# A change to a kernel

A Trainium2 kernel in raw Bass. Each change is traced through the code before it is run; then its result is given, and at the end why.

## The kernel

This version passes the check below. Parts that the changes do not touch are left out, as marked.

~~~python
from contextlib import ExitStack
import numpy as np
import concourse.bass as bass
from concourse import mybir
F32 = mybir.dt.float32
F32R = mybir.dt.float32r
BF16 = mybir.dt.bfloat16
ACT = mybir.ActivationFunctionType
ALU = mybir.AluOpType
AX = mybir.AxisListType
P = 128
D = 128
T = 256
TILES = T // P
BANK = 512
RING = 4
LN_EPS = 1e-5
MASKED = -1e30
class Seq:
    def __init__(self, number, parity, of):
        self.number, self.parity, self.of = number, parity, of
        self.first = isinstance(number, int) and number == 0
    def before(self):
        return Seq(self.number - 1, 1 - self.parity, self.of)
    def tiles(self, whole):
        return whole[:, bass.ds(self.number * TILES, TILES), :]
    def tile(self, whole, t):
        return whole[:, bass.ds(self.number * TILES + t, 1), :].rearrange("p a d -> p (a d)")
def pipeline(eng, n_seq, step, stages=3):
    def at(number):
        return Seq(number, number % 2, n_seq) if 0 <= number < n_seq else None
    for s in range(4):
        step(*(at(s - stage) for stage in range(stages)))
    with eng.Fori(0, (n_seq - 4) // 2) as k:
        for s in (4, 5):
            step(*(Seq(k * 2 + (s - stage), (s - stage) % 2, n_seq) for stage in range(stages)))
    for s in range(n_seq, n_seq + stages - 1):
        step(*(at(s - stage) for stage in range(stages)))
def lagging(i, lag, units, back, done):
    return (i - lag, back) if i >= lag else (i - lag + units, done)
class Count:
    def __init__(self, sem, order, front=(), done=(), last=()):
# ... lines 43 to 49 stand in the diff
        before = sum(len(self.events(s, of)) for s in range(self.ramp))
        return before - self.ramp * len(self.order) + self.order.index(event)
    def place(self, event, seq):
        step = seq.number + self.part[event]
        if isinstance(step, int):
            return sum(len(self.events(s, seq.of)) for s in range(step)) \
                + self.events(step, seq.of).index(event)
        return step * len(self.order) + self.steady(event, seq.of)
    def done(self, event, seq):
        return self.place(event, seq) + 1
    def slot(self, event, seq, slots):
        if isinstance(seq.number, int):
            return self.place(event, seq) % slots
        odd = (seq.parity + self.part[event]) % 2
        return (odd * len(self.order) + self.steady(event, seq.of)) % slots
class Ring:
    def __init__(self, banks, filled, drained, order, front=(), done=(), last=()):
        assert 2 * len(order) % len(banks) == 0
        self.banks = banks
        self.filled = Count(filled, order, front, done, last)
        self.drained = Count(drained, order, front, done, last)
    def bank(self, job, seq):
        return self.banks[self.filled.slot(job, seq, len(self.banks))]
    def wait_free(self, pe, job, seq):
        ring = len(self.banks)
        place = self.filled.place(job, seq)
        if not (isinstance(place, int) and place < ring):
            pe.wait_ge(self.drained.sem, place - (ring - 1))
    def wait_filled(self, eng, job, seq):
        eng.wait_ge(self.filled.sem, self.filled.done(job, seq))
    def wait_drained(self, eng, job, seq):
        eng.wait_ge(self.drained.sem, self.drained.done(job, seq))
def wait_apart(nc, eng, c, sem, value):
    eng.wait_ge(sem, value)
    nc.vector.tensor_copy(c["carrier"][:, 0:1], c["eps"][:, 0:1])
PRE_NORM = ["stats0", "stats1", "mv0", "mv1", "xn0", "xn1"]
POST_NORM = ["ystats0", "ystats1", "ymv0", "ymv1", "yn0"]
COPIED_NORM = POST_NORM + ["yn1"]
RSQRT = ["var", "rstd", "yvar", "yrstd"]
class Norm:
    def __init__(self, nc, ctx, prefix, vec, rst, c):
        def sb(name, shape):
            return ctx.enter_context(nc.sbuf_tensor(prefix + name, shape, F32))
        self.nc, self.vec, self.rst, self.c = nc, vec, rst, c
        self.stats = {"": sb("stats", [P, TILES, 6]), "y": sb("ystats", [P, TILES, 6])}
        self.mv = {"": sb("mv", [P, TILES, 2]), "y": sb("ymv", [P, TILES, 2])}
        self.var = {"": sb("var", [P, TILES]), "y": sb("yvar", [P, TILES])}
        self.rstd = {"": sb("rstd", [P, TILES]), "y": sb("yrstd", [P, TILES])}
        self.xn = sb("xn", [P, TILES, D])
        self.yn = sb("yn", [P, TILES, D])
    def rsqrt(self, pool, which, seq):
        nc, vec, rst = self.nc, self.vec, self.rst
        pool.wait_ge(vec.sem, vec.done(which + "mv1", seq))
        nc.gpsimd.tensor_tensor(self.var[which][:, :], self.mv[which][:, :, 1], self.c["eps"][:, 0:TILES],
                                ALU.add)\
            .then_inc(rst.sem, 1)
        pool.wait_ge(rst.sem, rst.done(which + "var", seq))
        nc.gpsimd.tensor_tensor(self.rstd[which][:, :], self.var[which][:, :],
                                self.c["minus_half"][:, 0:TILES], ALU.pow).then_inc(rst.sem, 1)
    def moments(self, dve, which, seq, tiles):
        nc, vec = self.nc, self.vec
        for t in range(TILES):
            nc.vector.bn_stats(self.stats[which][:, t], tiles[t]).then_inc(vec.sem, 1)
        wait_apart(nc, dve, self.c, vec.sem, vec.done(f"{which}stats{TILES - 1}", seq))
        for t in range(TILES):
            nc.vector.bn_aggr(self.mv[which][:, t], self.stats[which][:, t]).then_inc(vec.sem, 1)
    def scaled(self, which, t, out, tile):
        mv, rstd = self.mv[which], self.rstd[which]
        return self.nc.vector.tensor_scalar(out, tile, mv[:, t, 0:1], rstd[:, t:t + 1],
                                            ALU.subtract, ALU.mult)
    def pre(self, dve, seq, x, to_act):
        self.pre_moments(dve, seq, x)
        self.pre_scaled(dve, seq, x, to_act)
    def pre_moments(self, dve, seq, x):
        self.moments(dve, "", seq, [seq.tile(x, t) for t in range(TILES)])
    def pre_scaled(self, dve, seq, x, to_act, keep=None):
        dve.wait_ge(self.rst.sem, self.rst.done("rstd", seq))
        for t in range(TILES if keep is not None else 0):
            self.scaled("", t, seq.tile(keep, t), seq.tile(x, t))
        if not seq.first:
            to_act.wait_filled(dve, "xnT", seq.before())
        for t in range(TILES):
            self.scaled("", t, self.xn[:, t], seq.tile(x, t)).then_inc(self.vec.sem, 1)
# ... lines 133 to 135 left out
    def post_moments(self, dve, seq, ring, job):
        bank = ring.bank(job, seq)
        wait_apart(self.nc, dve, self.c, ring.filled.sem, ring.filled.done(job, seq))
        self.moments(dve, "y", seq, [bank[:, t * D:(t + 1) * D] for t in range(TILES)])
    def post_scaled(self, dve, seq, x, ring, job):
        nc, vec = self.nc, self.vec
        bank = ring.bank(job, seq)
        dve.wait_ge(self.rst.sem, self.rst.done("yrstd", seq))
        self.scaled("y", 0, self.yn[:, 0], bank[:, 0:D]).then_inc(vec.sem, 1)
        self.scaled("y", 1, self.yn[:, 1], bank[:, D:2 * D]).then_inc(ring.drained.sem, 1)
        dve.wait_ge(vec.sem, vec.done("yn0", seq))
        ring.wait_drained(dve, job, seq)
# ... lines 148 to 150 left out
    def post_copied_scaled(self, dve, seq, x, y):
        nc, vec = self.nc, self.vec
        dve.wait_ge(self.rst.sem, self.rst.done("yrstd", seq))
        for t in range(TILES):
            self.scaled("y", t, self.yn[:, t], y[:, t]).then_inc(vec.sem, 1)
        dve.wait_ge(vec.sem, vec.done("yn1", seq))
# ... lines 157 to 159 left out
ROWS = 32
BITS = 6
NT = 7
def token_attention(nc, n_seq, x, w, c):
    units = [f"{n}.{kind}" for n in range(GROUPS) for kind in ("i1a", "i1b", "i0")]
    turns = len(units)
    SHIFT, EXP, LAG, SLOTS, TANHS = 1, 2, 4, 6, 4
    VALUES, LATE_VALUES = {LAG + 3: "yT0", LAG + 6: "yT1"}, {LAG + 9 - turns: "yT2", LAG + 13 - turns: "yT3"}
    PROJECT = LAG + 2
    DIVIDE, BACK, OUT = LAG + 2, LAG + 4, LAG + 5
# ... lines 170 to 172 left out
    act_front = ["xnT", "right"]
    dve_front = [job for job in front_jobs if job not in act_front]
    act_order, dve_order = [], []
# ... lines 176 to 192 left out
    with ExitStack() as ctx:
        def sb(name, shape, dt=F32):
            return ctx.enter_context(nc.sbuf_tensor("t_" + name, shape, dt))
        def sem(name):
            return ctx.enter_context(nc.semaphore("t_" + name))
# ... lines 198 to 204 left out
        xnT = [sb(f"xnT{u}", [P, T]) for u in range(2)]
# ... lines 206 to 215 left out
        act_banks = [ctx.enter_context(nc.psum_tensor(f"t_act{i}", [P, BANK], F32)) for i in range(RING)]
        dve_banks = [ctx.enter_context(nc.psum_tensor(f"t_dve{i}", [P, BANK], F32)) for i in range(RING)]
        late_jobs = ["pT" + name for name in late(LAG)] + ["yT2", "yT3", "o0", "o1", "oT", "out"]
        to_act = Ring(act_banks, sem("act_filled"), sem("act_drained"), act_order, act_front, late_jobs)
        to_dve = Ring(dve_banks, sem("dve_filled"), sem("dve_drained"), dve_order, dve_front, late_jobs)
# ... lines 221 to 223 left out
        shifted = Count(sem("shifted"), in_turns(SHIFT), [], late(SHIFT))
        rounded = Count(sem("rounded"), dve_front, dve_front)
        split = Count(sem("split"), ["low"], ["low"])
        vec = Count(sem("vec"), PRE_NORM + COPIED_NORM, PRE_NORM, COPIED_NORM)
        rst = Count(sem("rst"), RSQRT, RSQRT[:2], RSQRT[2:])
        norm = Norm(nc, ctx, "t_", vec, rst, c)
# ... lines 230 to 438 left out
                nc.tensor.transpose(dve_banks[0][0:8, 0:TH], tw[:, 2, :], c["ident"][0:TH, 0:TH])\
# ... lines 440 to 560 left out
LAYERS, NH, HD = 2, 8, 64
INNER = NH * HD
WINDOW = 64
HID = 341
CHUNKS = [128, 128, 85]
# ... lines 566 to 568 left out
    tiles = n_seq * TILES
    with ExitStack() as ctx:
        def sb(name, shape):
            return ctx.enter_context(nc.sbuf_tensor("n_" + name, shape, F32))
        stats, mv = sb("stats", [P, tiles, 6]), sb("mv", [P, tiles, 2])
        var, rstd = sb("var", [P, tiles]), sb("rstd", [P, tiles])
        measured, added, inverted, written = (
            ctx.enter_context(nc.semaphore("n_" + name)) for name in ("measured", "added", "inverted", "written"))
        with nc.Block() as block:
            @block.vector
            def _(dve):
                for t in range(tiles):
                    nc.vector.bn_stats(stats[:, t], x[:, t]).then_inc(measured, 1)
                for t in range(tiles):
                    dve.wait_ge(measured, t + 1)
                    nc.vector.bn_aggr(mv[:, t], stats[:, t]).then_inc(measured, 1)
                for t in range(tiles):
                    if t % TILES == 0:
                        dve.wait_ge(inverted, t // TILES + 1)
                    nc.vector.tensor_scalar(z[:, t], x[:, t], mv[:, t, 0:1], rstd[:, t:t + 1],
                                            ALU.subtract, ALU.mult).then_inc(written, 1)
                dve.wait_ge(written, tiles)
            @block.gpsimd
            def _(pool):
                for t in range(0, tiles, TILES):
                    both = slice(t, t + TILES)
                    pool.wait_ge(measured, tiles + t + TILES)
                    nc.gpsimd.tensor_tensor(var[:, both], mv[:, both, 1], c["eps"][:, 0:TILES], ALU.add)\
                        .then_inc(added, 1)
                    pool.wait_ge(added, t // TILES + 1)
                    nc.gpsimd.tensor_tensor(rstd[:, both], var[:, both], c["minus_half"][:, 0:TILES],
                                            ALU.pow).then_inc(inverted, 1)
def window_attention(nc, n_seq, z, w, c, layer):
    entering, attending, leaving = ["zT"], ["KT", "QT", "S0", "S1", "P0", "Y0"], ["P1", "Y1", "yT0", "yT1", "out"]
# ... lines 603 to 607 left out
    SIDES, PAIRS, ONES = 2, NH // 2, HD + 1
    with ExitStack() as ctx:
        pre = f"w{layer}_"
        def sb(name, shape, dt=F32):
            return ctx.enter_context(nc.sbuf_tensor(pre + name, shape, dt))
        def sem(name):
            return ctx.enter_context(nc.semaphore(pre + name))
        def bank(name, banks):
            return ctx.enter_context(nc.psum_tensor(pre + name, [P, banks * BANK], F32))
        def ring(name, banks, order):
            return Ring(banks, sem(name + "_filled"), sem(name + "_drained"), order,
                        entering, attending, leaving)
# ... lines 620 to 622 left out
        hT = sb("hT", [P, T])
# ... lines 624 to 626 left out
        turned = {k: sb("turned" + k, [P, TILES, INNER]) for k in "KQ"}
# ... lines 628 to 634 left out
        bias = sb("bias", [P, TILES, SIDES, PAIRS])
# ... lines 636 to 651 left out
        setup, tables_done = sem("setup"), sem("tables_done")
        moved = [sem(f"moved{u}") for u in range(2)]
        def moves(seq):
            return 16 * seq.number + (32 - 16 * seq.parity)
# ... lines 656 to 660 left out
        with nc.Block() as block:
# ... lines 662 to 685 left out
                                            c["minus_half"][:, 0:TILES * NH], ALU.pow).then_inc(gps.sem, 1)
                def step(ahead, front, back, done):
                    for kind in "KQ" if front else "":
                        sin(kind, front)
                        power(kind, front)
                pipeline(pool, n_seq, step, 4)
            @block.sync
            def _(sp):
                def step(ahead, front, back, done):
                    if front:
                        short.wait_drained(sp, "V1", front)
                        u = front.parity
                        sp.dma_start(v_mid[u][0:HD, :, :], v[u][HD:P, 0, :, :]).then_inc(moved[u], 16)
                        sp.dma_start(v_mid[u][HD:P, :, :], v[u][0:HD, 1, :, :]).then_inc(moved[u], 16)
                pipeline(sp, n_seq, step, 4)
# ... lines 701 to 811 left out
            def _(act):
# ... lines 813 to 836 left out
                def exps(t, back):
# ... lines 838 to 842 left out
                    for side in range(SIDES):
                        for i in range(PAIRS):
                            h = t * NH + 2 * i + side
                            ins = nc.scalar.activation(
                                probs[:, t, side, i, :], scores[:, side, i, :], ACT.Exp,
                                bias=bias[:, t, side, i:i + 1], scale=inv["Q"][back.parity][:, h:h + 1])
# ... lines 849 to 878 left out
            def _(pe):
                def scores(t, back):
# ... lines 881 to 897 left out
                    ins.then_inc(of[job].filled.sem, 1)
                def projected(kind, front):
# ... lines 900 to 902 left out
                    at = "QKV".index(kind) * INNER
# ... lines 904 to 907 left out
                    ins.then_inc(of[kind].filled.sem, 1)
                def values_projected(t, front):
                    short.wait_free(pe, f"V{t}", front)
                    nc.tensor.matmul(short.bank(f"V{t}", front)[:, :], hT[:, t * P:(t + 1) * P],
                                     w["wqkv"][:, layer, 2 * INNER:3 * INNER], start=True, stop=True)\
                        .then_inc(short.filled.sem, 1)
                def transposed(job, seq, blocks):
# ... lines 915 to 917 left out
                        ins = nc.tensor.transpose(out[:, b * P:(b + 1) * P], block_, c["ident"][:, :])
                    ins.then_inc(of[job].filled.sem, 1)
# ... lines 920 to 925 left out
                def attended(t, done):
# ... lines 927 to 929 left out
                    if t:
                        pe.wait_ge(moved[u], moves(done))
# ... lines 932 to 944 left out
                    ins.then_inc(of[job].filled.sem, 1)
# ... lines 946 to 948 left out
                def step(ahead, front, back, done):
                    if front:
                        projected("K", front)
                    if back:
                        pe.wait_ge(turn.sem, turn.done("unit.K", back))
                        transposed("KT", back, [b for t in range(TILES) for b in columns(turned["K"][:, t, :])])
                        pe.wait_ge(turn.sem, turn.done("add.Q", back))
# ... lines 956 to 972 left out
                    if ahead:
                        pe.wait_ge(copied.sem, copied.done("z", ahead))
                        transposed("zT", ahead, [z_copy[:, t] for t in range(TILES)])
                    if back:
                        scores(1, back)
                        probs_transposed(0, back)
                    if done:
                        short.wait_free(pe, "out", done)
                        short.wait_drained(pe, "yT1", done)
                        for t in range(TILES):
                            for pair in range(PAIRS):
                                ins = nc.tensor.matmul(short.bank("out", done)[:, t * D:(t + 1) * D],
                                                       yT[:, pair, t * P:(t + 1) * P],
                                                       w["wo"][:, layer, pair, :],
                                                       start=pair == 0, stop=pair == PAIRS - 1)
                        ins.then_inc(short.filled.sem, 1)
# ... lines 989 to 1133 stand in the diff
        for layer in range(LAYERS):
            window_attention(nc, n_seq, z, w, c, layer)
            gated_mlp(nc, n_seq, x, z, w, c, layer)
LH, LD = 16, 64
def latent_attention(nc, n_seq, x, w, c):
    pairs = LH * LD // P
    units = ["0.0", "0.1", "1.0", "1.1", "1.2", "1.3", "0.2", "0.3", "1.4", "1.5", "1.6", "1.7"]
    turns = len(units) // 2
    DIVIDE, LAG, SLOTS = 1, 2, 6
    values_at, late_values_at = {4: "yT0", 5: "yT1"}, {1: "yT2", 2: "yT3"}
    last_unit = {"yT0": "1.1", "yT1": "1.3", "yT2": "1.5", "yT3": "1.7"}
    OUT = 3
    projected_at = {2: ["v0.0", "v1.0"], 3: ["v0.1", "v1.1"]}
    front_at = {1: ["xnT"], 2: ["latT"], 3: ["q0"], 4: ["k0", "q1", "k1"], 5: ["q2", "k2", "q3", "k3"]}
# ... lines 1148 to 1150 left out
    act_order, dve_order = [], []
    for i in range(turns):
        act_order += ["s" + name for name in twins(i)]
# ... lines 1154 to 1162 left out
    with ExitStack() as ctx:
        def sb(name, shape, dt=F32):
            return ctx.enter_context(nc.sbuf_tensor("l_" + name, shape, dt))
        def sem(name):
            return ctx.enter_context(nc.semaphore("l_" + name))
# ... lines 1168 to 1170 left out
        xnT = sb("xnT", [P, T])
# ... lines 1172 to 1178 left out
        act_banks = [ctx.enter_context(nc.psum_tensor(f"l_act{i}", [P, BANK], F32)) for i in range(6)]
        dve_banks = [ctx.enter_context(nc.psum_tensor(f"l_dve{i}", [P, BANK], F32)) for i in range(2)]
        to_act = Ring(act_banks, sem("act_filled"), sem("act_drained"), act_order, front_jobs,
                      late_values_at.values())
        to_dve = Ring(dve_banks, sem("dve_filled"), sem("dve_drained"), dve_order, [],
                      ["pT" + name for name in late_units] + ["out"])
        maxed = Count(sem("maxed"), units)
        turned = units[-2 * DIVIDE:] + units[:-2 * DIVIDE]
        inverted = Count(sem("inverted"), turned, [], units[-2 * DIVIDE:])
        divided = Count(sem("divided"), turned, [], units[-2 * DIVIDE:])
        vec = Count(sem("vec"), PRE_NORM + COPIED_NORM, PRE_NORM, COPIED_NORM)
        rst = Count(sem("rst"), RSQRT, RSQRT[:2], RSQRT[2:])
        norm = Norm(nc, ctx, "l_", vec, rst, c)
        with nc.Block() as block:
            @block.gpsimd
            def _(pool):
                def step(front, back, done):
                    for i in range(turns):
# ... lines 1197 to 1201 left out
                        for name in twins(j) if seq else []:
                            t, hs = unit(name)
                            at = units.index(name)
                            pool.wait_ge(inverted.sem, inverted.done(name, seq))
                            p = probs[:, at % SLOTS, :].rearrange("p (h j) -> p h j", h=len(hs))
                            nc.gpsimd.tensor_tensor(
                                p, p, sums[:, at, 0:len(hs)].unsqueeze(2)
                                .broadcast_to((P, len(hs), P * (t + 1))), ALU.mult).then_inc(divided.sem, 1)
                pipeline(pool, n_seq, step)
            @block.vector
            def _(dve):
                def step(front, back, done):
                    for i in range(turns):
# ... lines 1215 to 1224 left out
                        for name in twins(j) if seq else []:
                            at, heads = units.index(name), len(unit(name)[1])
# ... lines 1227 to 1248 left out
            def _(act):
                def exps(name, back):
                    t, hs = unit(name)
                    at, width = units.index(name), P * (t + 1)
# ... lines 1253 to 1258 left out
                    for s in range(len(hs)):
                        ins = nc.scalar.activation(
                            probs[:, at % SLOTS, s * width:(s + 1) * width],
                            bank[:, s * width:(s + 1) * width], ACT.Exp,
                            bias=neg_max[:, at, s:s + 1], accum_out=sums[:, at, s:s + 1])
# ... lines 1264 to 1397 left out
EXPERTS, EF = 8, 256
NOT_A_LOGIT, TAKEN = -3.0e38, 3.0e38
def experts_layer(nc, n_seq, x, w, c, out_dram, finished):
    turns = EXPERTS
    half = EXPERTS // 2
    LATE_SUM, SUM, XNT, ROUTER, ROUTE = 1, half + 1, 3, 4, 6
    act_order = [f"h{e}" for e in range(XNT + 1)] + ["xnT"] + [f"h{e}" for e in range(XNT + 1, EXPERTS)]
    late_outputs = ["y0.1", "y1.1"]
    dve_order = late_outputs + ["y0.0", "y1.0", "router"]
# ... lines 1407 to 1410 left out
    moments = PRE_NORM[:4]
    vec_order = moments + late_sums + PRE_NORM[4:] + COPIED_NORM + sums + places + mixes
    vec_front, vec_done = PRE_NORM + places + mixes, late_sums + COPIED_NORM
    with ExitStack() as ctx:
        def sb(name, shape, dt=F32):
            return ctx.enter_context(nc.sbuf_tensor("e_" + name, shape, dt))
        def sem(name):
            return ctx.enter_context(nc.semaphore("e_" + name))
        xnT = [sb(f"xnT{u}", [P, T]) for u in range(2)]
        hT = sb("hT", [P, 2, EF // P, T])
# ... lines 1421 to 1428 left out
        first = sb("first", [P, TILES, EXPERTS])
        weight = [sb(f"weight{u}", [P, TILES, EXPERTS]) for u in range(2)]
        acc = sb("acc", [P, TILES, D])
        act_banks = [ctx.enter_context(nc.psum_tensor(f"e_act{i}", [P, BANK], F32)) for i in range(3)]
        dve_banks = [ctx.enter_context(nc.psum_tensor(f"e_dve{i}", [P, BANK], F32)) for i in range(5)]
        to_act = Ring(act_banks, sem("act_filled"), sem("act_drained"), act_order, ["xnT"])
        to_dve = Ring(dve_banks, sem("dve_filled"), sem("dve_drained"), dve_order, ["router"], late_outputs)
        vec = Count(sem("vec"), vec_order, vec_front, vec_done)
        rst = Count(sem("rst"), RSQRT, RSQRT[:2], RSQRT[2:])
        lead_done = Count(sem("lead_done"), ["diff", "lead"], ["diff", "lead"])
        updated = Count(sem("updated"), ["x"], [], ["x"])
        norm = Norm(nc, ctx, "e_", vec, rst, c)
        setup = sem("setup")
        with nc.Block() as block:
            @block.gpsimd
            def _(pool):
                nc.gpsimd.memset(logits[:, :, EXPERTS:], NOT_A_LOGIT).then_inc(setup, 1)
                nc.gpsimd.memset(pair[:, :, 2:], NOT_A_LOGIT).then_inc(setup, 1)
                def step(front, back, done):
                    if front:
                        norm.rsqrt(pool, "", front)
                    if done:
                        norm.rsqrt(pool, "y", done)
                    if front:
                        pool.wait_ge(vec.sem, vec.done("best1", front))
                        nc.gpsimd.tensor_tensor(diff[:, :], best[:, :, 0], best[:, :, 1], ALU.subtract)\
                            .then_inc(lead_done.sem, 1)
                pipeline(pool, n_seq, step)
# ... lines 1457 to 1509 left out
                def step(front, back, done):
                    if front:
                        norm.pre_moments(dve, front, x)
                    if done:
                        add_outputs(1, done)
                    if front:
                        norm.pre_scaled(dve, front, x, to_act)
                    if done:
                        wait_apart(nc, dve, c, to_dve.drained.sem, to_dve.drained.done("y1.1", done))
                        norm.post_copied_moments(dve, done, acc)
                        norm.post_copied_scaled(dve, done, x, acc).then_inc(updated.sem, 1)
                    if back:
                        add_outputs(0, back)
                    if front:
                        choose(front)
                        mix(front)
                pipeline(dve, n_seq, step)
            @block.scalar
            def _(act):
                def step(front, back, done):
                    for i in range(turns):
# ... lines 1531 to 1535 left out
                        if front and i == XNT:
                            to_act.wait_filled(act, "xnT", front)
# ... lines 1538 to 1545 left out
            def _(pe):
                def hidden(e, back):
# ... lines 1548 to 1552 left out
                    ins.then_inc(to_act.filled.sem, 1)
                def output(e, seq):
                    to_act.wait_drained(pe, f"h{e}", seq)
                    for t in range(TILES):
# ... lines 1557 to 1564 left out
                        if e % half == half - 1:
                            ins.then_inc(to_dve.filled.sem, 1)
                def step(front, back, done):
                    for i in range(turns):
                        if back:
                            if i == 0:
                                to_act.wait_drained(pe, "xnT", back)
# ... lines 1572 to 1575 left out
                        if front and i == XNT:
                            to_act.wait_free(pe, "xnT", front)
                            for t in range(TILES):
                                pe.wait_ge(vec.sem, vec.done(f"xn{t}", front))
                                ins = nc.tensor.transpose(to_act.bank("xnT", front)[:, t * P:(t + 1) * P],
                                                          norm.xn[:, t], c["ident"][:, :])
                            ins.then_inc(to_act.filled.sem, 1)
                        if front and i == ROUTER:
                            to_act.wait_drained(pe, "xnT", front)
# ... lines 1585 to 1590 left out
                            ins.then_inc(to_dve.filled.sem, 1)
                pipeline(pe, n_seq, step)
            @block.sync
            def _(sp):
                with sp.Fori(0, n_seq) as s:
                    sp.wait_ge(updated.sem, s + 1)
                    sp.dma_start(out_dram[:, bass.ds(s * TILES, TILES), :], x[:, bass.ds(s * TILES, TILES), :])\
                        .then_inc(finished, 16)
                sp.wait_ge(finished, 16 * n_seq)
def load(nc, name, pairs):
    with nc.semaphore(name) as loaded, nc.Block() as block:
        @block.sync
        def _(sp):
            for out, source in pairs:
                sp.dma_start(out, source).then_inc(loaded, 16)
            sp.wait_ge(loaded, 16 * len(pairs))
def chip_constants(nc, ctx, d):
    def sb(name, shape, dt=F32):
        return ctx.enter_context(nc.sbuf_tensor(name, shape, dt))
    c = {
        "ident": sb("ident_sb", [P, P]),
        "ident_bf": sb("ident_bf", [P, P], BF16),
        "mask_rows": sb("mask_rows", [P, 4, P], BF16),
        "mask_cols": sb("mask_cols", [P, P], BF16),
        "mask_window": sb("mask_window", [P, SPAN], BF16),
        "pick": sb("pick_sb", [2 * LH, LH * P], F32R),
        "pick8": sb("pick8_sb", [2 * NH, NH * P], F32R),
# ... lines 1618 to 1624 stand in the diff
        def st(name, shape):
            return staging.enter_context(nc.sbuf_tensor(name, shape, F32))
        masks, window = st("masks_f32", [P, 2, P]), st("window_f32", [P, SPAN])
        pick, pick8 = st("pick_f32", [2 * LH, LH * P]), st("pick8_f32", [2 * NH, NH * P])
        ready = c["ready"] = ctx.enter_context(nc.semaphore("constants_ready"))
        load(nc, "constants_loaded", [
            (c["ident"][:, :], d["ident"]), (c["next"][:, :, :], d["next_mat"]),
            (masks[:, :, :], d["masks"]), (window[:, :], d["window_mat"]),
            (pick[:, :], d["pick"]), (pick8[:, :], d["pick8_mat"])])
        with nc.Block() as block:
            @block.vector
            def _(dve):
                for out, source in ((c["ident_bf"], c["ident"][:, :]),
                                    (c["mask_cols"], masks[:, 1]), (c["mask_window"], window[:, :]),
                                    (c["pick"], pick[:, :]), (c["pick8"], pick8[:, :])):
                    nc.vector.tensor_copy(out[:, :], source).then_inc(ready, 1)
                nc.vector.tensor_copy(c["mask_rows"][:, :, :],
                                      masks[:, 0].unsqueeze(1).broadcast_to((P, 4, P))).then_inc(ready, 1)
                nc.vector.memset(c["minus_half"][:, :], -0.5).then_inc(ready, 1)
                nc.vector.memset(c["eps"][:, :], LN_EPS).then_inc(ready, 1)
                nc.vector.memset(c["minus_one"][:, :], -1.0).then_inc(ready, 1)
                dve.wait_ge(ready, 9)
    return c
def token_phase(nc, n_seq, x, c, d):
    with ExitStack() as scope:
        def sb(name, shape, dt=F32):
            return scope.enter_context(nc.sbuf_tensor(name + "_sb", shape, dt))
# ... lines 1652 to 1666 left out
def ffn_phase(nc, n_seq, x, c, d):
    with ExitStack() as scope:
        def sb(name, shape, dt=F32):
            return scope.enter_context(nc.sbuf_tensor(name + "_sb", shape, dt))
# ... lines 1671 to 1674 left out
            "w1": sb("w1", [D, LAYERS, 2 * HID]),
            "w2": sb("w2", [P, LAYERS, 3, D]),
            "b1": sb("b1", [P, LAYERS, 2, 3]),
# ... lines 1678 to 1684 left out
        for layer in range(LAYERS):
# ... lines 1686 to 1693 left out
def latent_phase(nc, n_seq, x, c, d):
    with ExitStack() as scope:
        def sb(name, shape, dt=F32):
            return scope.enter_context(nc.sbuf_tensor(name + "_sb", shape, dt))
# ... lines 1698 to 1708 left out
def experts_phase(nc, n_seq, x, c, d, finished):
    with ExitStack() as scope:
        def sb(name, shape, dt=F32):
            return scope.enter_context(nc.sbuf_tensor(name + "_sb", shape, dt))
# ... lines 1713 to 1723 left out
def build(nc, n_seq, d, phases=(token_phase, ffn_phase, latent_phase)):
# ... lines 1725 to 1732 left out
def constants():
    f32 = np.float32
    row, col = np.arange(P)[:, None], np.arange(P)[None]
# ... lines 1736 to 1742 left out
    half = np.arange(0, HD, 2, dtype=f32)
# ... lines 1744 to 1781 left out
    w2 = np.zeros((P, LAYERS, 3, D), f32)
    b1 = np.zeros((P, LAYERS, 2, 3), f32)
    at = 0
    for n, rows in enumerate(CHUNKS):
# ... lines 1786 to 1810 left out
    n_seq = given["L0_attn_x"].shape[0]
# ... lines 1812 to 1818 left out
~~~

## The check

Each version is built for the chip and then run in the instruction-level simulator with its race detector on. The run must end, and the outputs must be finite and agree with the reference within bounds. A version can fail by a data race, a semaphore race, a deadlock, NaN or inf, wrong values, a read of memory that it has not written, or a refusal by the build. The simulator fills memory that was never written with NaN and refuses most reads of bytes that still belong to an earlier tile.

## Change 1, to the kernel above

~~~diff
--- before.py
+++ after.py
@@ -43,7 +43,7 @@
         self.sem, self.order = sem, list(order)
         assert len(set(self.order)) == len(self.order)
         self.part = {e: 0 if e in front else 2 if e in done else 3 if e in last else 1 for e in self.order}
-        self.ramp = 3 if last else 2
+        self.ramp = 3
     def events(self, step, of):
         return [e for e in self.order if 0 <= step - self.part[e] < of]
     def steady(self, event, of):
@@ -989,145 +989,193 @@
                     if back:
                         attended(0, back)
                 pipeline(pe, n_seq, step, 4)
+QUAD = 2 * TILES
+def quad(seq, whole):
+    return whole[:, bass.ds(seq.number * QUAD, QUAD), :]
 def gated_mlp(nc, n_seq, x, z, w, c, layer):
     last_layer = layer == LAYERS - 1
-    act_front, dve_front = ["xnT"], ["moved"]
-    act_order = ["g0", "g1", "g2"] + act_front
-    dve_order = dve_front + ["a0", "a1", "a2", "out"]
-    after = ["ystats0", "ystats1", "ymv0", "ymv1", "yn0", "yn1"] if last_layer else []
+    n_pairs = n_seq // 2
+    vec_order = ["mv"] + (["ymv"] if last_layer else []) + ["xn"] + (["yn"] if last_layer else [])
+    rst_order = ["var", "rstd"] + (["yvar", "yrstd", "x"] if last_layer else [])
+    leaving = ["ymv", "yn", "yvar", "yrstd", "x"]
+    gates, linears = [f"g{n}" for n in range(3)], [f"a{n}" for n in range(3)]
     with ExitStack() as ctx:
         pre = f"m{layer}_"
         def sb(name, shape, dt=F32):
             return ctx.enter_context(nc.sbuf_tensor(pre + name, shape, dt))
         def sem(name):
             return ctx.enter_context(nc.semaphore(pre + name))
-        h = sb("h", [P, TILES, D])
-        hT = [sb(f"hT{u}", [P, T]) for u in range(2)]
-        gate = sb("gate", [P, 3, T])
-        hidden = sb("hidden", [P, 3, T])
-        act_banks = [ctx.enter_context(nc.psum_tensor(f"{pre}act{i}", [P, BANK], F32)) for i in range(2)]
-        dve_banks = [ctx.enter_context(nc.psum_tensor(f"{pre}dve{i}", [P, BANK], F32)) for i in range(5)]
-        to_act = Ring(act_banks, sem("act_filled"), sem("act_drained"), act_order, act_front)
-        to_dve = Ring(dve_banks, sem("dve_filled"), sem("dve_drained"), dve_order, dve_front)
-        vec = Count(sem("vec"), after[:4] + PRE_NORM + after[4:], PRE_NORM, after)
-        rst = Count(sem("rst"), (RSQRT[2:] if last_layer else []) + RSQRT[:2], RSQRT[:2], RSQRT[2:])
-        own = Count(sem("own"), ["own"], ["own"])
-        norm = Norm(nc, ctx, pre, vec, rst, c)
+        def ring(name, banks, order, attending=()):
+            return Ring([ctx.enter_context(nc.psum_tensor(f"{pre}{name}{i}", [P, BANK], F32))
+                         for i in range(banks)],
+                        sem(name + "_filled"), sem(name + "_drained"), order, [], attending)
+        def count(name, order, attending=(), last=leaving):
+            return Count(sem(name), order, [], attending, last)
+        h = [sb(f"h{u}", [P, QUAD, D]) for u in range(2)]
+        stats, ystats = sb("stats", [P, QUAD, 6]), sb("ystats", [P, QUAD, 6])
+        mv, ymv = sb("mv", [P, QUAD, 2]), sb("ymv", [P, QUAD, 2])
+        var, yvar = sb("var", [P, QUAD]), sb("yvar", [P, QUAD])
+        rstd, yrstd = sb("rstd", [P, QUAD]), sb("yrstd", [P, QUAD])
+        xn, yn = sb("xn", [P, QUAD, D]), sb("yn", [P, QUAD, D])
+        hT = [sb(f"hT{u}", [P, BANK]) for u in range(2)]
+        gate = sb("gate", [P, 3, BANK])
+        hidden = sb("hidden", [P, 3, BANK])
+        gate_in = ring("g", 2, gates, gates)
+        linear_in = ring("a", 3, linears, linears)
+        turned = ring("x", 1, ["xnT"])
+        summed = ring("o", 2, ["out"], ["out"])
+        vec = count("vec", vec_order)
+        rst = count("rst", rst_order)
+        measured = count("measured", ["stats"] + (["ystats"] if last_layer else []), (), ["ystats"])
         setup = sem("setup")
+        shifted = [sem(f"shifted{u}") for u in range(2)]
+        def moves(seq):
+            return 32 * seq.number + (64 - 32 * seq.parity)
         with nc.Block() as block:
             @block.gpsimd
             def _(pool):
                 nc.gpsimd.memset(hidden[:, 2, :], 1.0).then_inc(setup, 1)
-                def step(front, back, done):
+                for u in range(2):
+                    nc.gpsimd.memset(h[u][0:1, :, D // 2:D], 0.0).then_inc(setup, 1)
+                def rsqrt(which, seq, spread, moments, out):
+                    pool.wait_ge(vec.sem, vec.done(which + "mv", seq))
+                    nc.gpsimd.tensor_tensor(spread[:, :], moments[:, :, 1], c["eps"][:, 0:QUAD], ALU.add)\
+                        .then_inc(rst.sem, 1)
+                    pool.wait_ge(rst.sem, rst.done(which + "var", seq))
+                    nc.gpsimd.tensor_tensor(out[:, :], spread[:, :], c["minus_half"][:, 0:QUAD], ALU.pow)\
+                        .then_inc(rst.sem, 1)
+                def step(ahead, front, back, done):
+                    if front:
+                        rsqrt("", front, var, mv, rstd)
                     if done and last_layer:
-                        norm.rsqrt(pool, "y", done)
-                    if front:
-                        norm.rsqrt(pool, "", front)
-                pipeline(pool, n_seq, step)
+                        rsqrt("y", done, yvar, ymv, yrstd)
+                        pool.wait_ge(vec.sem, vec.done("yn", done))
+                        nc.gpsimd.tensor_tensor(quad(done, x), quad(done, x), yn[:, :, :], ALU.add)\
+                            .then_inc(rst.sem, 1)
+                pipeline(pool, n_pairs, step, 4)
+            @block.sync
+            def _(sp):
+                sp.wait_ge(setup, 3)
+                def step(ahead, front, back, done):
+                    if ahead:
+                        u = ahead.parity
+                        if not (isinstance(ahead.number, int) and ahead.number < 2):
+                            sp.wait_ge(vec.sem, vec.done("xn", ahead.before().before()))
+                        half = slice(D // 2, D)
+                        whole = quad(ahead, z)
+                        sp.dma_start(h[u][:, :, 0:D // 2], whole[:, :, 0:D // 2]).then_inc(shifted[u], 16)
+                        sp.dma_start(h[u][1:P, :, half], whole[0:P - 1, :, half]).then_inc(shifted[u], 16)
+                        for s in range(2):
+                            ends = z[P - 1:P, bass.ds(ahead.number * QUAD + s * TILES, 1), half]
+                            sp.dma_start(h[u][0:1, s * TILES + 1:s * TILES + 2, half], ends)\
+                                .then_inc(shifted[u], 16)
+                pipeline(sp, n_pairs, step, 4)
             @block.vector
             def _(dve):
-                dve.wait_ge(setup, 1)
-                def step(front, back, done):
+                dve.wait_ge(setup, 3)
+                def moments(which, seq, tiles, groups, out):
+                    for t in range(QUAD):
+                        ins = nc.vector.bn_stats(groups[:, t], tiles[t])
+                    ins.then_inc(measured.sem, 1)
+                    wait_apart(nc, dve, c, measured.sem, measured.done(which + "stats", seq))
+                    for t in range(QUAD):
+                        ins = nc.vector.bn_aggr(out[:, t], groups[:, t])
+                    ins.then_inc(vec.sem, 1)
+                def scaled(which, seq, out, tiles, moments_, factor):
+                    dve.wait_ge(rst.sem, rst.done(which + "rstd", seq))
+                    for t in range(QUAD):
+                        ins = nc.vector.tensor_scalar(out[:, t], tiles[t], moments_[:, t, 0:1],
+                                                      factor[:, t:t + 1], ALU.subtract, ALU.mult)
+                    ins.then_inc(vec.sem, 1)
+                def gated(n, back):
+                    rows = CHUNKS[n]
+                    linear_in.wait_filled(dve, f"a{n}", back)
+                    gate_in.wait_drained(dve, f"g{n}", back)
+                    nc.vector.scalar_tensor_tensor(
+                        hidden[0:rows, n, :], linear_in.bank(f"a{n}", back)[0:rows, :],
+                        w["b1"][0:rows, layer, 0, n:n + 1], gate[0:rows, n, :], ALU.add, ALU.mult)\
+                        .then_inc(linear_in.drained.sem, 1)
+                def step(ahead, front, back, done):
+                    if front:
+                        u = front.parity
+                        wait_apart(nc, dve, c, shifted[u], moves(front))
+                        moments("", front, [h[u][:, t] for t in range(QUAD)], stats, mv)
                     if done and last_layer:
-                        wait_apart(nc, dve, c, to_dve.drained.sem, to_dve.drained.done("out", done))
-                        norm.moments(dve, "y", done, [done.tile(z, t) for t in range(TILES)])
+                        wait_apart(nc, dve, c, summed.drained.sem, summed.drained.done("out", done))
+                        moments("y", done, [quad(done, z)[:, t] for t in range(QUAD)], ystats, ymv)
+                    if back:
+                        gated(0, back)
                     if front:
                         if not front.first:
-                            dve.wait_ge(vec.sem, vec.done("xn1", front.before()))
-                        nc.vector.tensor_scalar(h[:, :, 0:D // 2], front.tiles(z)[:, :, 0:D // 2], 1.0, None,
-                                                ALU.mult).then_inc(own.sem, 1)
-                        to_dve.wait_filled(dve, "moved", front)
-                        nc.vector.tensor_copy(
-                            h[:, :, D // 2:D],
-                            to_dve.bank("moved", front)[:, 0:D].rearrange("p (a d) -> p a d", a=TILES))\
-                            .then_inc(to_dve.drained.sem, 1)
-                        dve.wait_ge(own.sem, own.done("own", front))
-                        wait_apart(nc, dve, c, to_dve.drained.sem, to_dve.drained.done("moved", front))
-                        norm.moments(dve, "", front, [h[:, t] for t in range(TILES)])
-                        dve.wait_ge(rst.sem, rst.done("rstd", front))
-                        if not front.first:
-                            to_act.wait_filled(dve, "xnT", front.before())
-                        for t in range(TILES):
-                            norm.scaled("", t, norm.xn[:, t], h[:, t]).then_inc(vec.sem, 1)
+                            turned.wait_filled(dve, "xnT", front.before())
+                        scaled("", front, xn, [h[u][:, t] for t in range(QUAD)], mv, rstd)
+                    if back:
+                        gated(1, back)
                     if done and last_layer:
-                        dve.wait_ge(rst.sem, rst.done("yrstd", done))
-                        for t in range(TILES):
-                            norm.scaled("y", t, norm.yn[:, t], done.tile(z, t)).then_inc(vec.sem, 1)
-                        dve.wait_ge(vec.sem, vec.done("yn1", done))
-                        nc.vector.tensor_tensor(done.tiles(x), done.tiles(x), norm.yn[:, :, :], ALU.add)
+                        if not done.first:
+                            dve.wait_ge(rst.sem, rst.done("x", done.before()))
+                        scaled("y", done, yn, [quad(done, z)[:, t] for t in range(QUAD)], ymv, yrstd)
                     if back:
-                        for n, rows in enumerate(CHUNKS):
-                            to_dve.wait_filled(dve, f"a{n}", back)
-                            to_act.wait_drained(dve, f"g{n}", back)
-                            nc.vector.scalar_tensor_tensor(
-                                hidden[0:rows, n, :], to_dve.bank(f"a{n}", back)[0:rows, 0:T],
-                                w["b1"][0:rows, layer, 0, n:n + 1], gate[0:rows, n, :], ALU.add, ALU.mult)\
-                                .then_inc(to_dve.drained.sem, 1)
-                        to_dve.wait_filled(dve, "out", back)
+                        gated(2, back)
+                        summed.wait_filled(dve, "out", back)
                         nc.vector.tensor_tensor(
-                            back.tiles(z), back.tiles(z),
-                            to_dve.bank("out", back)[:, 0:T].rearrange("p (a d) -> p a d", a=TILES),
-                            ALU.add).then_inc(to_dve.drained.sem, 1)
-                pipeline(dve, n_seq, step)
+                            quad(back, z), quad(back, z),
+                            summed.bank("out", back)[:, :].rearrange("p (a d) -> p a d", a=QUAD),
+                            ALU.add).then_inc(summed.drained.sem, 1)
+                pipeline(dve, n_pairs, step, 4)
             @block.scalar
             def _(act):
-                def step(front, back, done):
-                    if back:
-                        for n, rows in enumerate(CHUNKS):
-                            to_act.wait_filled(act, f"g{n}", back)
-                            nc.scalar.activation(gate[0:rows, n, :], to_act.bank(f"g{n}", back)[0:rows, 0:T],
-                                                 ACT.Gelu, bias=w["b1"][0:rows, layer, 1, n:n + 1])\
-                                .then_inc(to_act.drained.sem, 1)
-                    if front:
-                        to_act.wait_filled(act, "xnT", front)
-                        nc.scalar.activation(hT[front.parity][:, :], to_act.bank("xnT", front)[:, 0:T],
+                def gelu(n, back):
+                    rows = CHUNKS[n]
+                    gate_in.wait_filled(act, f"g{n}", back)
+                    nc.scalar.activation(gate[0:rows, n, :], gate_in.bank(f"g{n}", back)[0:rows, :],
+                                         ACT.Gelu, bias=w["b1"][0:rows, layer, 1, n:n + 1])\
+                        .then_inc(gate_in.drained.sem, 1)
+                def step(ahead, front, back, done):
+                    for n in range(3) if back else []:
+                        gelu(n, back)
+                    if front:
+                        turned.wait_filled(act, "xnT", front)
+                        nc.scalar.activation(hT[front.parity][:, :], turned.bank("xnT", front)[:, :],
                                              ACT.Identity, scale=w["ln_g"][:, layer:layer + 1],
                                              bias=w["ln_b"][:, layer:layer + 1])\
-                            .then_inc(to_act.drained.sem, 1)
-                pipeline(act, n_seq, step)
+                            .then_inc(turned.drained.sem, 1)
+                pipeline(act, n_pairs, step, 4)
             @block.tensor
             def _(pe):
-                def step(front, back, done):
-                    if front:
-                        to_dve.wait_free(pe, "moved", front)
-                        bank = to_dve.bank("moved", front)
-                        for t in range(TILES):
-                            out = bank[:, t * HD:(t + 1) * HD]
-                            own, ahead = front.tile(z, t)[:, HD:D], front.tile(z, 0)[:, HD:D]
-                            ins = nc.tensor.matmul(out, c["next"][:, 0, :], own, start=True, stop=t == 0)
-                            if t == 1:
-                                ins = nc.tensor.matmul(out, c["next"][:, 1, :], ahead,
-                                                       start=False, stop=True)
-                        ins.then_inc(to_dve.filled.sem, 1)
+                def products(chunks, back):
+                    out = summed.bank("out", back)
+                    linear_in.wait_drained(pe, f"a{chunks[-1]}", back)
+                    for n in chunks:
+                        rows = CHUNKS[n] + (n == len(CHUNKS) - 1)
+                        for t in range(QUAD):
+                            ins = nc.tensor.matmul(out[:, t * D:(t + 1) * D],
+                                                   hidden[0:rows, n, t * P:(t + 1) * P],
+                                                   w["w2"][0:rows, layer, n, :], start=n == 0 and t == 0,
+                                                   stop=n == len(CHUNKS) - 1 and t == QUAD - 1)
+                    return ins
+                def step(ahead, front, back, done):
                     if back:
-                        u, col = back.parity, 0
-                        to_act.wait_drained(pe, "xnT", back)
+                        turned.wait_drained(pe, "xnT", back)
                         for n, rows in enumerate(CHUNKS):
-                            for name, ring, at in (("g", to_act, HID), ("a", to_dve, 0)):
-                                ring.wait_free(pe, f"{name}{n}", back)
-                                nc.tensor.matmul(ring.bank(f"{name}{n}", back)[0:rows, 0:T],
-                                                 w["w1"][:, layer, at + col:at + col + rows], hT[u][:, :],
-                                                 start=True, stop=True).then_inc(ring.filled.sem, 1)
-                            col += rows
-                    if front:
-                        to_act.wait_free(pe, "xnT", front)
-                        for t in range(TILES):
-                            pe.wait_ge(vec.sem, vec.done(f"xn{t}", front))
-                            ins = nc.tensor.transpose(to_act.bank("xnT", front)[:, t * P:(t + 1) * P],
-                                                      norm.xn[:, t], c["ident"][:, :])
-                        ins.then_inc(to_act.filled.sem, 1)
+                            for name, ring_, at in (("g", gate_in, HID), ("a", linear_in, 0)):
+                                ring_.wait_free(pe, f"{name}{n}", back)
+                                col = at + sum(CHUNKS[:n])
+                                nc.tensor.matmul(ring_.bank(f"{name}{n}", back)[0:rows, :],
+                                                 w["w1"][:, layer, col:col + rows], hT[back.parity][:, :],
+                                                 start=True, stop=True).then_inc(ring_.filled.sem, 1)
+                    if front:
+                        turned.wait_free(pe, "xnT", front)
+                        pe.wait_ge(vec.sem, vec.done("xn", front))
+                        for t in range(QUAD):
+                            ins = nc.tensor.transpose(turned.bank("xnT", front)[:, t * P:(t + 1) * P],
+                                                      xn[:, t], c["ident"][:, :])
+                        ins.then_inc(turned.filled.sem, 1)
                     if back:
-                        to_dve.wait_free(pe, "out", back)
-                        to_dve.wait_drained(pe, "a2", back)
-                        for t in range(TILES):
-                            for n, rows in enumerate(CHUNKS):
-                                rows = rows + (n == len(CHUNKS) - 1)
-                                ins = nc.tensor.matmul(to_dve.bank("out", back)[:, t * D:(t + 1) * D],
-                                                       hidden[0:rows, n, t * P:(t + 1) * P],
-                                                       w["w2"][0:rows, layer, n, :],
-                                                       start=n == 0, stop=n == len(CHUNKS) - 1)
-                        ins.then_inc(to_dve.filled.sem, 1)
-                pipeline(pe, n_seq, step)
+                        summed.wait_free(pe, "out", back)
+                        products([0, 1], back)
+                        products([2], back).then_inc(summed.filled.sem, 1)
+                pipeline(pe, n_pairs, step, 4)
 def ffn_layers(nc, n_seq, x, w, c):
     with nc.sbuf_tensor("z", [P, n_seq * TILES, D], F32) as z:
         normalise(nc, n_seq, x, z, c)
@@ -1618,7 +1666,7 @@
         "next": sb("next_sb", [P, 2, P]),
         "minus_half": sb("minus_half", [P, 16]),
         "minus_one": sb("minus_one", [P, 16]),
-        "eps": sb("eps", [P, TILES]),
+        "eps": sb("eps", [P, 2 * TILES]),
         "carrier": sb("carrier", [P, 1]),
     }
     with ExitStack() as staging:
~~~

### Trace

1. Hunks in order.
 - `Count.ramp` becomes 3 for every `Count`.
 - `gated_mlp` works on pairs of sequences: `QUAD = 4` tiles, `n_pairs = n_seq // 2`, four stages (ahead, front, back, done).
 - Buffers: `h[2]`, `hT[2]`, `xn`, `yn`, `gate`, `hidden` at 512 columns. Rings: g 2 banks, a 3, x 1, o 2. Counts: `vec`, `rst`, `measured`. Semaphores: `setup`, `shifted[2]`.
 - SP loads and shifts z into `h` by DMA. Pool adds `yn` to `x`. DVE, ACT and PE steps are rewritten, with one accumulation group over the whole "out" bank.
 - `eps` grows to `[P, 4]`.

2. Does `ramp = 3` break counts elsewhere? `steady` gives events in steps 0..ramp-1, minus ramp*len, plus the index. Where the highest part is 2, step 2 already holds every event, so the third term adds len and subtracts len. For `turned` (part 1): ramp 2 gives 1-2 = -1, ramp 3 gives 2-3 = -1. The value is the same as long as step 2 is full, which needs more than 2 units; the pipeline's four opening steps assume that already.

3. Parts in the new counts. `count(name, order)` passes front `[]`, done `()`, last `leaving`, so `mv`, `xn`, `var`, `rstd` have part 1 and `ymv`, `yn`, `yvar`, `yrstd`, `x` have part 3. These match stages front=1, done=3. Gates, linears and "out" get part 2, which is back. `xnT` has part 1.
 DVE increments `vec` in a step as mv, ymv, xn, yn, exactly `vec_order`. Pool increments var, rstd, yvar, yrstd, x, exactly `rst_order`. `measured` is stats, ystats. In layer 0 the y entries are absent from both the orders and the code.

4. Ring arithmetic. The assertion 2*len % banks: 6%2, 6%3, 2%1, 2%2 are all 0. Gate place for pair n: step n+2, before = 3, 3-9 = -6, so 3(n+2)-6+idx = 3n+idx. Pair 0 g2 has place 2 and waits drained >= 1, which is g0. In the loop, odd pair, g1: slot (3-6+1)%2 = 0, and place 3n+1 is even for odd n. They agree. Banks total 8 of [P, 512] F32, one 2 KiB bank each: exactly PSUM's size.

5. Does the trip count cover every pair? With 8 pairs: steps 0..3, then two trips give 4,5,6,7, then 8,9,10. An odd number of pairs, 9 for example, would lose a step. `n_seq` comes from `given["L0_attn_x"].shape[0]`, which is not printed, and nor is any assertion. This stays a residual risk and no finding.

6. The shift itself. `h[u][1:P, :, half] <- whole[0:P-1, :, half]` moves each token down by one. Row 0: s=0 writes tile 1 from z row 127 tile 0; s=1 writes tile 3 from tile 2. Tiles 0 and 2 row 0 keep the memset zero, as a sequence start should. The other half is copied straight. Every byte of `h[u]` thus has a writer: the memsets reach SP and DVE through `wait_ge(setup, 3)`, all three increments being needed. The four DMAs write disjoint regions. Partitions are carried by dim 0 on both sides.

7. DMA semaphores. Four times 16 = 64 per pair and parity. `moves`: pair 0 gives 64, pair 1 gives 32+64-32 = 64, pair 2 gives 128, pair 3 gives 96+64-32 = 128. The Trainium skill's DMA page warns that two DMAs sharing a semaphore make intermediate values meaningless; here only the full total of all outstanding DMAs is waited for. Can pair n's DMAs add while pair n-2's wait is open? SP waits `vec.done("xn", ahead.before().before())`, and DVE issues that xn after its own wait on `shifted[u]`, so no. The same wait closes the overwrite of `h[u]`, since both `bn_stats` and the scaling read it before the last xn increment.

8. z. DMA reads of pair n end before DVE adds to pair n, because DVE waited `shifted` for n a step earlier. Quads at different numbers do not overlap. `moments("y", done...)` waits for out drained first.

9. Moments chain. Four `bn_stats`, only the last incrementing; DVE is strict FIFO, and the wait on the last plus the carrier copy stands before `bn_aggr`. `mv` reaches Pool through `vec`, and the scaling waits rstd, which Pool made after that. Overwriting `mv` at n+1 follows DVE's wait for rstd(n). `rstd` is rewritten after mv(n+1), later on DVE than the scaling that reads it. The eps slice 0:4 now lies within `[P, 4]`, filled by the whole memset.

10. `xn`: DVE waits xnT filled of the previous pair before overwriting. `yn`: it waits `rst.done("x", done.before())`, and Pool waits `yn` before its add. The Pool add has three SBUF F32 operands, legal there; no other engine touches `x` in this block. After the block, the latent phase reads `x`. The old last DVE add carried no increment, and its `yn` and the z memory were released before the next phase, so the block's end had to order it; what the end does for Pool is not printed.

11. PE group. `products([0, 1])` issues n=0 t=0 with start, then t=1,2,3 without. M is 128, so start clears the bits of all four quadrants of the bank; t=1..3 find clear bits and overwrite; n=1 and n=2 add. No other start touches this bank in between, since the other matmuls use other rings. Values are right. N is 512 for gates and linears, one bank. Chunk 2 uses 86 rows, row 85 being the ones from the memset, never overwritten since `gated` writes 0:85. The w1 columns are `at + sum(CHUNKS[:n])`, as before.

12. Reuse of `hidden`, `gate`, `hT`. DVE rewrites hidden[0] after a0(b+1) filled, and PE issues that matmul after out(b)'s products, completing in order. ACT rewrites gate[n] after g_n(b+1) filled, behind PE's wait for a2(b) drained. ACT rewrites hT of n+2 after xnT(n+2) filled, behind back n on PE. `gated` waits both a filled and g drained; only one operand is PSUM.

13. Deadlock, middle step. PE: back matmuls, where g2 needs ACT's g0; then xn(front); then products. DVE: moments front, moments done, gated 0 (already fed), xn (rstd from Pool, xnT of the previous pair), gated 1, yn, gated 2, out. Pool: rstd front, yrstd done, then yn. PE waits for xn before products, and DVE's xn comes before its wait for out. ACT runs the gelus, then xnT, with PE filling in that order. SP needs only xn of two pairs back. No cycle. The last steps hold only front, back or done and need nothing new.

14. Space. New buffers: h 4096, xn and yn 4096, hT 4096, gate and hidden 12288 bytes, about 24.5 KiB against about 11 KiB before. The total rests on unprinted sizes, so no sum is possible.

15. Weighing. No printed line yields a fault. The riskiest new access is SP's DMA overwriting `h[u]`, closed by `sp.wait_ge(vec.sem, vec.done("xn", ahead.before().before()))` together with `moves(front)`. Left over are the number of pairs, space, and the unprinted end of the block after Pool's add. The forecast is a pass.

Verdict before the run: it passes the check (chance of passing: 79 in 100).

### Result

The version failed with a data race.

~~~text
RaceCondition: Single-core race (core 0)
WRITE(carrier) without proper synchronization with prior op WRITE(carrier) which is DVE instruction #3761, but this WRITE is only synchronized with DVE instructions through #3760.
Prior Instruction I-10327 : DVE TensorCopy wait:S[m1_measured]>=3 out=[dt.float32@carrier_set:[[1, 128], [1, 1]]] in=[dt.float32@eps_set:[[4, 128], [1, 1]]] 
Current Instruction I-10333 : DVE TensorCopy wait:S[m1_o_drained]>=1 out=[dt.float32@carrier_set:[[1, 128], [1, 1]]] in=[dt.float32@eps_set:[[4, 128], [1, 1]]] 
~~~

## Why change 1 failed

Another version passed the same check. Against the failing version:

~~~diff
--- before.py
+++ after.py
@@ -79,9 +79,9 @@
         eng.wait_ge(self.filled.sem, self.filled.done(job, seq))
     def wait_drained(self, eng, job, seq):
         eng.wait_ge(self.drained.sem, self.drained.done(job, seq))
-def wait_apart(nc, eng, c, sem, value):
+def wait_apart(nc, eng, c, sem, value, at=0):
     eng.wait_ge(sem, value)
-    nc.vector.tensor_copy(c["carrier"][:, 0:1], c["eps"][:, 0:1])
+    nc.vector.tensor_copy(c["carrier"][:, at:at + 1], c["eps"][:, 0:1])
 PRE_NORM = ["stats0", "stats1", "mv0", "mv1", "xn0", "xn1"]
 POST_NORM = ["ystats0", "ystats1", "ymv0", "ymv1", "yn0"]
 COPIED_NORM = POST_NORM + ["yn1"]
@@ -1077,7 +1077,7 @@
                     for t in range(QUAD):
                         ins = nc.vector.bn_stats(groups[:, t], tiles[t])
                     ins.then_inc(measured.sem, 1)
-                    wait_apart(nc, dve, c, measured.sem, measured.done(which + "stats", seq))
+                    wait_apart(nc, dve, c, measured.sem, measured.done(which + "stats", seq), 1 if which else 0)
                     for t in range(QUAD):
                         ins = nc.vector.bn_aggr(out[:, t], groups[:, t])
                     ins.then_inc(vec.sem, 1)
@@ -1098,10 +1098,10 @@
                 def step(ahead, front, back, done):
                     if front:
                         u = front.parity
-                        wait_apart(nc, dve, c, shifted[u], moves(front))
+                        wait_apart(nc, dve, c, shifted[u], moves(front), 2)
                         moments("", front, [h[u][:, t] for t in range(QUAD)], stats, mv)
                     if done and last_layer:
-                        wait_apart(nc, dve, c, summed.drained.sem, summed.drained.done("out", done))
+                        wait_apart(nc, dve, c, summed.drained.sem, summed.drained.done("out", done), 3)
                         moments("y", done, [quad(done, z)[:, t] for t in range(QUAD)], ystats, ymv)
                     if back:
                         gated(0, back)
@@ -1667,7 +1667,7 @@
         "minus_half": sb("minus_half", [P, 16]),
         "minus_one": sb("minus_one", [P, 16]),
         "eps": sb("eps", [P, 2 * TILES]),
-        "carrier": sb("carrier", [P, 1]),
+        "carrier": sb("carrier", [P, 4]),
     }
     with ExitStack() as staging:
         def st(name, shape):
~~~

The race is between two writes of `carrier`. `wait_apart` always writes the same column, `c["carrier"][:, 0:1]`. The checker asks that the later write be covered by an increment on the earlier one or on a compute instruction issued behind it, or one that follows that increment, or by an explicit drain.

`m1_measured>=3` is `stats` of pair 2: steps 1 and 2 give counts 1 and 2, and step 3 gives 3. That copy is followed by four `bn_aggr`, whose last increment goes to `vec`. DVE does not wait for it. Next comes `wait_apart(nc, dve, c, summed.drained.sem, ...)` for pair 0. Its `m1_o_drained>=1` was met by DVE's own `quad(back, z)` add in step 2, before the first copy. DVE is therefore known complete only through #3760, likely the last `bn_stats`, and #3761 is the copy. Layer 0 lacks the `done` branch, so m1 is the first to show it.

The `at` parameter, `3` on the `out` wait and the four-column `carrier` separate the pair. By the printed waits, columns 1 and 2 are not needed for it (not run).

The rule comes from the message. On a chip both copies write the same `eps` value, no printed line reads `carrier`, and the Trainium skill's PSUM page calls the VectorE queue strict FIFO. Only the checker objects; the repair removes the overlap without changing any result.

The trace in hindsight. Step 9 names "the wait on the last plus the carrier copy" and treats the copy as spacing, never as a write. Step 8 passes the second `wait_apart` with "waits for out drained first". No step listed the writes of `carrier`, although in the last layer a `step` with both `front` and `done` writes the same element four times: two direct calls and one inside each `moments`. Step 15's "No printed line yields a fault" is therefore false. The assumption was that queue order suffices for DVE after DVE.

The removed code shows what protected it. The `out` wait stood first in the step, after the previous step's `dve.wait_ge(rst.sem, rst.done("rstd", front))` or its `yrstd` twin. Pool's `rstd` or `yrstd` increment follows `vec`'s, so it covers the preceding copy. The `moved` wait used an increment issued after the previous copy. `experts_layer` likewise runs `pre_scaled` before its `y1.1` wait. Moving `moments("", front, ...)` directly ahead of the `out` wait left no such wait between.

Step 14's listed buffers sum to 24576 bytes, 24 KiB; the small statistics add only a few hundred bytes, so "about 24.5" is slightly high. The remaining count values hold.

To carry over. When a reordering puts two calls of a helper that writes one shared scratch element side by side, check that the second call's wait needs an increment on a compute instruction that the same engine issued after the first call's write, or one that follows that increment, or that an explicit drain stands between them. A count met by an increment issued before the first write does not order that write for this checker, even on one engine.
